# A change to a kernel

A Trainium2 kernel in Tile for eight cores. Each change is traced through the code before it is run; then its result is given, and at the end why.

## The reference

~~~python
import numpy as np
import jax
import jax.numpy as jnp
def _softmax(x, axis=-1):
    return jax.nn.softmax(x, axis=axis)
def _gelu(x):
    return jax.nn.gelu(x, approximate=True)
def _silu(x):
    return jax.nn.silu(x)
def _sigmoid(x):
    return jax.nn.sigmoid(x)
def _layernorm(x, axis=-1, eps=1e-05):
    m = jnp.mean(x, axis=axis, keepdims=True)
    v = jnp.var(x, axis=axis, keepdims=True)
    return (x - m) / jnp.sqrt(v + eps)
def _scatter_add(tgt, idx, src, axis=0):
    return tgt.at[idx].add(src)
def _segment_sum(src, seg, n):
    return jax.ops.segment_sum(src, seg, n)
kernel_name = 'mk_recurrent_d1_jaxref_r8_c8ed87'
def setup_float32(seed: int=0):
    np.random.seed(seed)
    _w = jnp.asarray
    def _L0_attn_setup():
        import jax, jax.numpy as jnp
        import numpy as np
        EMBED = 512
        H = 32
        KV = 8
        D = EMBED // H
        REP = H // KV
        def _rope(t, cos, sin):
            t = t.reshape(*t.shape[:-1], 2, D // 2)
            t1, t2 = (t[..., 0, :], t[..., 1, :])
            return jnp.concatenate([t1 * cos - t2 * sin, t1 * sin + t2 * cos], axis=-1)
        key = jax.random.key(0)
        ks = jax.random.split(key, 7)
        B, S = (1, 256)
        x = jax.random.normal(ks[0], (B, S, EMBED), dtype=jnp.float32)
        wq = jax.random.normal(ks[1], (EMBED, EMBED), dtype=jnp.float32) * 0.02
        bq = jax.random.normal(ks[2], (EMBED,), dtype=jnp.float32) * 0.02
        wk = jax.random.normal(ks[3], (EMBED, KV * D), dtype=jnp.float32) * 0.02
        bk = jax.random.normal(ks[4], (KV * D,), dtype=jnp.float32) * 0.02
        wv = jax.random.normal(ks[5], (EMBED, KV * D), dtype=jnp.float32) * 0.02
        bv = jax.random.normal(ks[6], (KV * D,), dtype=jnp.float32) * 0.02
        return {'x': x, 'wq': wq, 'bq': bq, 'wk': wk, 'bk': bk, 'wv': wv, 'bv': bv}
    _L0_attn_in = _L0_attn_setup()
    def _L0_ffn_setup():
        import jax, jax.numpy as jnp
        import numpy as np
        C_CLAMP = 0.5
        EPS = 1e-06
        key = jax.random.key(0)
        ks = jax.random.split(key, 6)
        B_, S, D, O, R, E = (4, 256, 512, 512, 16, 8)
        x = jax.random.normal(ks[0], (B_, S, D), dtype=jnp.float32)
        W = jax.random.normal(ks[1], (O, D), dtype=jnp.float32) * (1.0 / np.sqrt(D))
        b = jax.random.normal(ks[2], (O,), dtype=jnp.float32) * 0.01
        A = jax.random.normal(ks[3], (E, D, R), dtype=jnp.float32) * (1.0 / np.sqrt(D))
        Bm = jax.random.normal(ks[4], (E, R, O), dtype=jnp.float32) * (1.0 / np.sqrt(R))
        p_scores = jax.random.uniform(ks[5], (E,), dtype=jnp.float32)
        return {'x': x, 'W': W, 'b': b, 'A': A, 'B': Bm, 'p_scores': p_scores}
    _L0_ffn_in = _L0_ffn_setup()
    _d = {'L0_attn_x': _L0_attn_in['x'], 'L0_attn_wq': _L0_attn_in['wq'], 'L0_attn_bq': _L0_attn_in['bq'], 'L0_attn_wk': _L0_attn_in['wk'], 'L0_attn_bk': _L0_attn_in['bk'], 'L0_attn_wv': _L0_attn_in['wv'], 'L0_attn_bv': _L0_attn_in['bv'], 'L0_ffn_W': _L0_ffn_in['W'], 'L0_ffn_b': _L0_ffn_in['b'], 'L0_ffn_A': _L0_ffn_in['A'], 'L0_ffn_B': _L0_ffn_in['B'], 'L0_ffn_p_scores': _L0_ffn_in['p_scores']}
    _x0 = _d['L0_attn_x']
    _d['L0_attn_x'] = jax.random.normal(jax.random.fold_in(jax.random.key(0), 1), (1, 1024, 512), dtype=_x0.dtype)
    del _x0
    return _d
def reference_float32(L0_attn_x, L0_attn_wq, L0_attn_bq, L0_attn_wk, L0_attn_bk, L0_attn_wv, L0_attn_bv, L0_ffn_W, L0_ffn_b, L0_ffn_A, L0_ffn_B, L0_ffn_p_scores):
    def _L0_attn_ref(x, wq, bq, wk, bk, wv, bv):
        import jax, jax.numpy as jnp
        import numpy as np
        EMBED = 512
        H = 32
        KV = 8
        D = EMBED // H
        REP = H // KV
        def _rope(t, cos, sin):
            t = t.reshape(*t.shape[:-1], 2, D // 2)
            t1, t2 = (t[..., 0, :], t[..., 1, :])
            return jnp.concatenate([t1 * cos - t2 * sin, t1 * sin + t2 * cos], axis=-1)
        B, S, E = x.shape
        xq = (x @ wq + bq).reshape(B, S, H, D)
        xk = (x @ wk + bk).reshape(B, S, KV, D)
        xv = (x @ wv + bv).reshape(B, S, KV, D)
        inv_freq = 1.0 / 10000.0 ** (jnp.arange(0, D, 2, dtype=jnp.float32) / D)
        ang = jnp.arange(S, dtype=jnp.float32)[:, None] * inv_freq[None, :]
        cos, sin = (jnp.cos(ang)[:, None, :], jnp.sin(ang)[:, None, :])
        q = _rope(xq, cos, sin)
        k = _rope(xk, cos, sin)
        k = jnp.repeat(k, REP, axis=2)
        v = jnp.repeat(xv, REP, axis=2)
        scores = jnp.einsum('bqhd,bkhd->bhqk', q, k) / jnp.sqrt(jnp.float32(D))
        probs = jax.nn.softmax(scores.astype(jnp.float32), axis=-1)
        out = jnp.einsum('bhqk,bkhd->bqhd', probs, v).reshape(B, S, E)
        return out
    def _L0_ffn_ref(x, W, b, A, B, p_scores):
        import jax, jax.numpy as jnp
        import numpy as np
        C_CLAMP = 0.5
        EPS = 1e-06
        z = jnp.einsum('bsd,od->bso', x, W) + b
        u = jnp.einsum('bsd,edr->ebsr', x, A)
        m = jnp.einsum('ebsr,ero,e->bso', u, B, p_scores)
        norm_z = jnp.linalg.norm(z, axis=-1, keepdims=True)
        norm_m = jnp.linalg.norm(m, axis=-1, keepdims=True)
        gamma = jnp.minimum(C_CLAMP * norm_z / (norm_m + EPS), 1.0)
        return z + gamma * m
    x = L0_attn_x
    xn = _layernorm(x, axis=-1)
    s = _L0_attn_ref(xn, L0_attn_wq, L0_attn_bq, L0_attn_wk, L0_attn_bk, L0_attn_wv, L0_attn_bv)
    g = _silu(_L0_ffn_ref(xn, L0_ffn_W, L0_ffn_b, L0_ffn_A, L0_ffn_B, L0_ffn_p_scores))
    x = x + s * g
    return x
_drawn_inputs = setup_float32
def setup_float32(seed=0):
    import zlib
    import numpy as np
    out = dict(_drawn_inputs(seed))
    spreads = {}
    factors = {'L0_attn_wq': 8.0,
     'L0_attn_bq': 8.0,
     'L0_attn_wk': 8.0,
     'L0_attn_bk': 8.0,
     'L0_attn_wv': 4.183,
     'L0_ffn_W': 2.852,
     'L0_ffn_b': 25.559,
     'L0_ffn_A': 5.79,
     'L0_ffn_B': 5.755,
     'L0_ffn_p_scores': 8.0,
     'L0_attn_bv': 4.493}
    for name, (base, spread) in spreads.items():
        noise = np.random.default_rng([zlib.crc32(name.encode()), seed]).standard_normal(out[name].shape)
        drawn = base * np.exp(spread * noise) if base else spread * noise
        out[name] = jnp.asarray(drawn.astype(out[name].dtype))
    for name, factor in factors.items():
        out[name] = (out[name] * factor).astype(out[name].dtype)
    return out
def setup_inputs():
    return {k: jnp.asarray(v).astype(jnp.bfloat16) for k, v in setup_float32(0).items()}
def reference(**inputs):
    out = reference_float32(**{k: v.astype(jnp.float32) for k, v in inputs.items()})
    return jax.tree.map(lambda v: v.astype(jnp.bfloat16), out)
~~~

## The kernel

This version passes the check below.

~~~python
import contextlib
import numpy as np
import concourse.bass as bass
from concourse import mybir
from concourse.replica_groups import get_cc_xor_peer_info
F32, BF, FH, I32 = mybir.dt.float32, mybir.dt.bfloat16, mybir.dt.float16, mybir.dt.int32
ALU = mybir.AluOpType
ACTF = mybir.ActivationFunctionType
ET = mybir.EngineType
SHIFT = 55.0
L_MIN, L_MAX = 1024 * float(np.exp(-70.0)), float(np.exp(75.0))
def input_shard_spec():
    return {}
def rope_tables():
    inv = 1.0 / 10000.0 ** (np.arange(0, 16, 2, dtype=np.float32) / 16)
    ang = np.arange(1024, dtype=np.float32)[None, :] * inv[:, None]
    c8, s8 = np.cos(ang), np.sin(ang)
    cs = np.concatenate([c8, c8, -s8, s8]).astype(np.float16)
    return np.tile(cs, (4, 2)), np.ascontiguousarray(cs.T)
def kernel(tc, ins, outs):
    nc = tc.nc
    ins = {k: v[tuple([slice(None)] * len(v.shape))] for k, v in ins.items()}
    x = ins["L0_attn_x"][0]
    out = outs[0][0]
    wq, bq, wk, bk, wv, bv = (ins["L0_attn_" + n] for n in ("wq", "bq", "wk", "bk", "wv", "bv"))
    W, b, A, Bm, ps = (ins["L0_ffn_" + n] for n in ("W", "b", "A", "B", "p_scores"))
    ktab_np, qtab_np = rope_tables()
    ktab_d = nc.inline_tensor(ktab_np, name="ktab")
    qtab_d = nc.inline_tensor(qtab_np, name="qtab")
    id_d = nc.inline_tensor(np.eye(128, dtype=np.float16), name="idh")
    id32_d = nc.inline_tensor(np.eye(128, dtype=np.float32), name="idf")
    with contextlib.ExitStack() as es:
        cst = es.enter_context(tc.sbuf_pool(name="cst", bufs=1))
        wrk = es.enter_context(tc.sbuf_pool(name="wrk", bufs=3))
        pp = es.enter_context(tc.sbuf_pool(name="pp", bufs=6))
        psS = es.enter_context(tc.psum_pool(name="psS", bufs=2))
        psA = es.enter_context(tc.psum_pool(name="psA", bufs=1))
        psW = es.enter_context(tc.psum_pool(name="psW", bufs=2))
        es.enter_context(tc.manual_schedule(engines={ET.PE, ET.Activation, ET.DVE, ET.Pool, ET.SP}))
        def sb(shape, dt, name):
            return cst.tile(shape, dt, name=name)
        xs = [sb([128, 512], BF, f"x{j}") for j in range(8)]
        ktab = sb([128, 1024], FH, "ktab_s")
        qtab = sb([128, 32], FH, "qtab_s")
        idh = sb([128, 128], FH, "idh_s")
        idf = sb([128, 128], F32, "idf_s")
        wk_r = sb([128, 4, 128], BF, "wk_r")
        wv_r = sb([128, 4, 128], BF, "wv_r")
        wq_r = sb([128, 4, 512], BF, "wq_r")
        bqb = sb([1, 512], BF, "bqb")
        bfb = sb([128, 512], BF, "bfb")
        bkr = sb([1, 128], BF, "bkr")
        bvb = sb([128, 128], BF, "bvb")
        WT = sb([128, 4, 512], BF, "WT")
        A_r = sb([128, 4, 8, 16], BF, "A_r")
        B_r = sb([128, 512], BF, "B_r")
        p_c = sb([128, 1], BF, "p_c")
        wq_v = wq.rearrange("(c p) n -> p c n", p=128)
        def arms():
            for arm in tc.SwitchCoreId([ET.SP], n=128):
                rank = arm.logical % 8
                def lx(j):
                    g = (rank + j) % 8
                    nc.sync.dma_start(out=xs[j][:], in_=x[g * 128:(g + 1) * 128, :])
                yield rank * 128, lx
        nc.scalar.preload_act_table_set("abs_reciprocal_sqrt_and_small")
        for o, lx in arms():
            lx(0)
            lx(1)
        nc.scalar.dma_start(out=idh[:], in_=id_d[:, :])
        nc.scalar.dma_start(out=wk_r[:], in_=wk.rearrange("(c p) n -> p c n", p=128))
        for o, lx in arms():
            nc.sync.dma_start(out=qtab[:], in_=qtab_d[o:o + 128, :])
            nc.sync.dma_start(out=ktab[:, 0:128], in_=ktab_d[:, o:o + 128])
        nc.scalar.dma_start(out=wq_r[:, :, 0:256], in_=wq_v[:, :, 0:256])
        nc.scalar.dma_start(out=wq_r[:, :, 256:512], in_=wq_v[:, :, 256:512])
        tc.no_sync_barrier()
        for o, lx in arms():
            lx(2)
            lx(3)
            nc.sync.dma_start(out=wv_r[:], in_=wv.rearrange("(c p) n -> p c n", p=128))
            nc.sync.dma_start(out=ktab[:, 128:1024], in_=ktab_d[:, o + 128:o + 1024])
        nc.sync.dma_start_transpose(out=WT[:], in_=W)
        for o, lx in arms():
            for j in range(4, 8):
                lx(j)
        nc.sync.dma_start(out=bfb[:], in_=b.unsqueeze(0).broadcast_to([128, 512]))
        for c in range(4):
            nc.sync.dma_start(out=A_r[:, c], in_=A[:, c * 128:(c + 1) * 128, :].rearrange("e p r -> p e r"))
        nc.sync.dma_start(out=B_r[:], in_=Bm.rearrange("e r o -> (e r) o"))
        nc.sync.dma_start(out=p_c[:], in_=ps.unsqueeze(1).broadcast_to([8, 16]).unsqueeze(2))
        nc.sync.dma_start(out=idf[:], in_=id32_d[:, :])
        nc.sync.dma_start(out=bvb[:], in_=bv.unsqueeze(0).broadcast_to([128, 128]))
        warm = sb([128, 512], BF, "warm")
        nc.gpsimd.memset(warm[:], 0.0)
        ones = sb([1, 128], FH, "ones")
        nc.gpsimd.memset(ones[:], 1.0)
        nc.gpsimd.dma_start(out=bqb[:], in_=bq.unsqueeze(0))
        nc.gpsimd.dma_start(out=bkr[:], in_=bk.unsqueeze(0))
        vaug = sb([128, 8, 8, 32], BF, "vaug")
        nc.gpsimd.memset(vaug[:, :, :, 16:32], 0.0)
        nc.gpsimd.memset(vaug[:, :, :, 16:17], 1.0)
        bkx = sb([1, 2, 4, 2, 16], BF, "bkx")
        dst, src = bkx[:].rearrange("p f j u d -> p (f j) u d"), bkr[:].rearrange("p (g d) -> p g d", d=16)
        nc.gpsimd.tensor_copy(out=dst[:, :, 0, :], in_=src)
        for h in range(2):
            nc.gpsimd.tensor_copy(out=dst[:, :, 1, h * 8:h * 8 + 8], in_=src[:, :, 8 - h * 8:16 - h * 8])
        Sb, Pb = {}, {}
        for i in range(2):
            Sb[i] = psS.tile([128, 2, 512], F32, name="S")
        def dummy(n, cols=512):
            for i in range(n):
                nc.tensor.matmul(Sb[1][:, 1, 0:cols], lhsT=warm[:, 0:128], rhs=warm[:, 0:cols], start=True, stop=True)
        def dummy2(n):
            d = psW.tile([128, 512], F32, name="dmy", tag="w")
            for i in range(n):
                nc.tensor.matmul(d[:], lhsT=warm[:, 0:128], rhs=warm[:], start=True, stop=True)
        dummy(7)
        wkx = sb([128, 4, 2, 4, 2, 16], BF, "wkx")
        def expand(eng, dst, src):
            eng(out=dst[:, :, 0, :], in_=src)
            for h in range(2):
                eng(out=dst[:, :, 1, h * 8:h * 8 + 8], in_=src[:, :, 8 - h * 8:16 - h * 8])
        def act_copy(out, in_):
            nc.scalar.activation(out=out, in_=in_, func=ACTF.Identity)
        khat = sb([128, 2, 1024], FH, "khat")
        xnT = [sb([128, 4, 128], FH, f"xnT{j}") for j in range(8)]
        xn = [sb([128, 512], FH, f"xn{j}") for j in range(8)]
        mv = sb([128, 8, 2], F32, "mv")
        lv = sb([128, 1], F32, "lv")
        rs = sb([128, 8], F32, "rs")
        nb = sb([128, 1], F32, "nb")
        epsb = sb([128, 1], F32, "epsb")
        shb = sb([128, 1], F32, "shb")
        nc.vector.memset(epsb[:], 1e-5)
        half = sb([128, 3], F32, "half")
        nc.vector.memset(half[:, 0:1], -0.5)
        nc.vector.memset(half[:, 1:3], 0.5)
        nc.vector.memset(shb[:], -SHIFT)
        def stats(j):
            st = wrk.tile([128, 6], F32, name="st")
            nc.vector.bn_stats(out=st[:], in_=xs[j][:])
            nc.vector.bn_aggr(out=mv[:, j], in_=st[:])
        def rstd0():
            nc.scalar.activation(out=rs[:, 0:1], in_=mv[:, 0, 1:2], func=ACTF.Abs_reciprocal_sqrt, bias=epsb[:])
        sts = {}
        def bn1(j):
            sts[j] = wrk.tile([128, 6], F32, name="st")
            nc.vector.bn_stats(out=sts[j][:], in_=xs[j][:])
        def LNs(j):
            bn1(j)
            bn2(j)
        def bn2(j):
            nc.vector.bn_aggr(out=mv[:, j], in_=sts[j][:])
            rsd(j)
        def rsd(j):
            nc.gpsimd.tensor_scalar(out=mv[:, j, 1:2], in0=mv[:, j, 1:2], scalar1=1e-5, scalar2=None, op0=ALU.add)
            nc.gpsimd.tensor_tensor(out=rs[:, j:j + 1], in0=mv[:, j, 1:2], in1=half[:, 0:1], op=ALU.pow)
        def norm(j):
            nc.vector.tensor_scalar(out=xn[j][:], in0=xs[j][:], scalar1=mv[:, j, 0:1], scalar2=rs[:, j:j + 1],
                                    op0=ALU.subtract, op1=ALU.mult)
        def norm_act(j):
            nc.gpsimd.tensor_scalar(out=nb[:], in0=mv[:, j, 0:1], scalar1=rs[:, j:j + 1], scalar2=-1.0,
                                    op0=ALU.mult, op1=ALU.mult)
            nc.scalar.activation(out=xn[j][:], in_=xs[j][:], func=ACTF.Identity, scale=rs[:, j:j + 1], bias=nb[:])
        def TD(j):
            nc.sync.dma_start_transpose(out=xnT[j][:], in_=xn[j][:])
        def T0():
            tp = psW.tile([128, 4, 128], FH, name="tp", tag="w")
            for c in range(4):
                nc.tensor.transpose(tp[:, c, :], xn[0][:, c * 128:(c + 1) * 128], idh[:])
            qbias(0, qp)
            for h in range(2):
                nc.vector.tensor_copy(out=xnT[0][:, 2 * h:2 * h + 2], in_=tp[:, 2 * h:2 * h + 2])
                qmm(0, qp, (2 * h, 2 * h + 1))
        def T(j, act=False):
            tp = psW.tile([128, 4, 128], FH, name="tp", tag="w")
            for c in range(4):
                nc.tensor.transpose(tp[:, c, :], xn[j][:, c * 128:(c + 1) * 128], idh[:])
            (act_copy if act else nc.vector.tensor_copy)(out=xnT[j][:], in_=tp[:])
        def Kmm(j, kp, halves=(0, 1)):
            for f in halves:
                for c in range(4):
                    nc.tensor.matmul(kp[:, f, :], lhsT=wkx[:, c, f].rearrange("p j u d -> p (j u d)"),
                                     rhs=xnT[j][:, c, :], start=c == 0, stop=c == 3)
        def Kev(j, kp, halves=(0, 1)):
            for f in halves:
                nc.vector.scalar_tensor_tensor(out=khat[:, f, j * 128:(j + 1) * 128], in0=kp[:, f], scalar=bkc[:, f:f + 1],
                                               in1=ktab[:, j * 128:(j + 1) * 128], op0=ALU.add, op1=ALU.mult)
        def K(j, f):
            kp = psW.tile([128, 2, 128], F32, name="kp", tag="w")
            Kmm(j, kp, (f,))
            Kev(j, kp, (f,))
        def V(j, act=False, vp=None):
            if vp is None:
                vp = psW.tile([128, 128], F32, name="vp", tag="w")
            Vmm(j, vp)
            Vev(j, act_copy if act else nc.vector.tensor_copy, vp)
        def Vmm(j, vp):
            for c in range(4):
                nc.tensor.matmul(vp[:], lhsT=xnT[j][:, c, :], rhs=wv_r[:, c, :], start=c == 0, stop=c == 3)
        def Vev(j, eng, vp):
            eng(out=vaug[:, j, :, 0:16], in_=vp[:].rearrange("p (g d) -> p g d", d=16))
        qz = sb([128, 2, 2, 4, 128], FH, "qz")
        mask = sb([128, 2], F32, "mask")
        nc.vector.memset(mask[:], 0.0)
        for g in range(4):
            nc.vector.memset(mask[32 * g:32 * g + 32, g % 2:g % 2 + 1], 1.0)
        qr = sb([128, 2, 4, 4, 2, 2, 8], FH, "qr")
        def qbias(f, qp):
            nc.tensor.matmul(qp[f][:], lhsT=ones[:], rhs=bqb[:, f * 256:(f + 1) * 256],
                             start=True, stop=False)
        def qmm(f, qp, cs=range(4)):
            for c in cs:
                nc.tensor.matmul(qp[f][:], lhsT=xnT[0][:, c, :], rhs=wq_r[:, c, f * 256:(f + 1) * 256],
                                 start=False, stop=c == 3)
        def qrope(f, qp):
            qv = qp[f][:].rearrange("p (j r d) -> p j r d", j=4, d=16)
            t1 = wrk.tile([128, 4, 4, 16], FH, name="t1")
            t2 = wrk.tile([128, 4, 4, 16], FH, name="t2")
            cosb = qtab[:, 0:16].unsqueeze(1).unsqueeze(1).broadcast_to([128, 4, 4, 16])
            nc.vector.tensor_tensor(out=t1[:].rearrange("p r j d -> p j r d"), in0=qv, in1=cosb, op=ALU.mult)
            t2v = t2[:].rearrange("p r j d -> p j r d")
            for h in range(2):
                sinb = qtab[:, 16 + h * 8:24 + h * 8].unsqueeze(1).unsqueeze(1).broadcast_to([128, 4, 4, 8])
                nc.vector.tensor_tensor(out=t2v[:, :, :, h * 8:h * 8 + 8], in0=qv[:, :, :, 8 - h * 8:16 - h * 8], in1=sinb, op=ALU.mult)
            return t1, t2
        def qadd(f, t1, t2):
            a1, a2 = (t[:].rearrange("p r j d -> p (r j) d").unsqueeze(2).broadcast_to([128, 16, 2, 16]) for t in (t1, t2))
            nc.vector.tensor_tensor(out=qr[:, f].rearrange("p r j u h e -> p (r j) u (h e)"), in0=a1, in1=a2, op=ALU.add)
        qts = {}
        def qT(f, pool, tag):
            qt = qts[f] = pool.tile([128, 4, 128], FH, name=f"qt{f}", tag=tag)
            for r in range(4):
                nc.tensor.transpose(qt[:, r, :], qr[:, f, r].rearrange("p j u h e -> p (j u h e)"), idh[:])
        def qTc(f, jjs=(0, 1)):
            for jj in jjs:
                nc.vector.tensor_scalar(out=qz[:, f, jj], in0=qts[f][:], scalar1=mask[:, jj:jj + 1], scalar2=None, op0=ALU.mult)
        order = [(0, 0), (1, 0), (0, 1), (1, 1)] + [(j, f) for j in range(2, 6) for f in range(2)] + [(6, 0), (7, 0)]
        units = [(j, f, jj) for j, f in order for jj in range(2)] + [(j, 1, jj) for jj in range(2) for j in (6, 7)]
        acc = {}
        def QK(i):
            j, f, jj = units[i]
            if i > 1:
                Sb[i] = psS.tile([128, 2, 512], F32, name="S")
            S = Sb[i]
            for u in range(2):
                nc.tensor.matmul(S[:, u, :], lhsT=khat[64 * u:64 * u + 64, f, j * 128:(j + 1) * 128],
                                 rhs=qz[64 * u:64 * u + 64, f, jj].rearrange("p r q -> p (r q)"),
                                 start=True, stop=True, tile_position=(64 * u, 0))
        def EXP(i):
            P = Pb[i] = pp.tile([128, 2, 512], BF, name="P")
            nc.scalar.activation(out=P[:], in_=Sb[i][:], func=ACTF.Exp, scale=0.25, bias=-SHIFT)
        npv = [0, 0]
        def PV(i):
            j, f, jj = units[i]
            if f not in acc:
                acc[f] = psA.tile([128, 4, 4, 32], F32, name=f"acc{f}", tag=f"a{f}")
            for u in range(2):
                for r in range(4):
                    k = npv[f]
                    o = Tl[:, u, r, :] if i >= 30 else acc[f][:, jj + 2 * u, r, 0:17]
                    nc.tensor.matmul(o, lhsT=Pb[i][:, u, r * 128:(r + 1) * 128], rhs=vaug[:, j, f * 4 + jj + 2 * u, 0:17],
                                     start=k == 0, stop=k == 127 or (f == 1 and k == 111))
                    npv[f] += 1
        g_t = sb([128, 512], F32, "g_t")
        xg = sb([128, 512], F32, "xg")
        z = sb([128, 512], F32, "z")
        m = sb([128, 512], F32, "m")
        uT = sb([128, 128], FH, "uT")
        def zmm(k):
            nc.tensor.matmul(zt[:], lhsT=xnT[0][:, k, :], rhs=WT[:, k, :], start=k == 0, stop=k == 3)
        def zev():
            nc.vector.tensor_tensor(out=z[:], in0=zt[:], in1=bfb[:], op=ALU.add)
        def ffu():
            up = psW.tile([128, 128], F32, name="up", tag="w")
            for c in range(4):
                nc.tensor.matmul(up[:], lhsT=A_r[:, c].rearrange("p e r -> p (e r)"), rhs=xnT[0][:, c, :],
                                 start=c == 0, stop=c == 3)
            nc.vector.tensor_scalar(out=uT[:], in0=up[:], scalar1=p_c[:], scalar2=None, op0=ALU.mult)
        def ffm():
            mp = psW.tile([128, 512], F32, name="mp", tag="w")
            nc.tensor.matmul(mp[:], lhsT=uT[:], rhs=B_r[:], start=True, stop=True)
            nc.vector.tensor_copy(out=m[:], in_=mp[:])
        fs = {}
        n2 = sb([128, 2], F32, "n2")
        nr = sb([128, 2], F32, "nr")
        def ffsq(src, col, k, eng=nc.vector):
            junk = wrk.tile([128, 512], F32, name="junk")
            eng.scalar_tensor_tensor(out=junk[:], in0=src[:], scalar=k, in1=src[:], op0=ALU.mult, op1=ALU.mult,
                                           accum_out=n2[:, col:col + 1])
        def ffn2():
            nc.gpsimd.tensor_tensor(out=nr[:], in0=n2[:], in1=half[:, 1:3], op=ALU.pow)
        def ffn3():
            gm = sb([128, 1], F32, "gm")
            nc.vector.tensor_scalar(out=gm[:], in0=nr[:, 1:2], scalar1=1e-6, scalar2=None, op0=ALU.add)
            nc.vector.reciprocal(out=gm[:], in_=gm[:])
            nc.vector.tensor_scalar(out=gm[:], in0=gm[:], scalar1=nr[:, 0:1], scalar2=1.0, op0=ALU.mult, op1=ALU.min)
            h = fs["h"] = sb([128, 512], F32, "h")
            nc.vector.scalar_tensor_tensor(out=h[:], in0=m[:], scalar=gm[:], in1=z[:], op0=ALU.mult, op1=ALU.add)
        def ffn4():
            e = fs["e"] = sb([128, 512], F32, "e")
            nc.scalar.activation(out=e[:], in_=fs["h"][:], func=ACTF.Exp, scale=-1.0)
        def ffr(k):
            sl = slice(k * 64, (k + 1) * 64)
            e = fs["e"]
            if k == 0:
                nc.vector.tensor_scalar(out=e[:], in0=e[:], scalar1=1.0, scalar2=None, op0=ALU.add)
            nc.vector.reciprocal(out=e[:, sl], in_=e[:, sl])
            if k % 2:
                ffn5(k // 2)
        def ffn5(q):
            e, h = fs["e"], fs["h"]
            sl = slice(q * 128, (q + 1) * 128)
            nc.gpsimd.tensor_tensor(out=g_t[:, sl], in0=h[:, sl], in1=e[:, sl], op=ALU.mult)
            gv = g_t[:, sl].rearrange("p (g r d) -> p g r d", r=4, d=16)
            bb = bvb[:, q * 32:(q + 1) * 32].rearrange("p (g d) -> p g d", d=16).unsqueeze(2).broadcast_to([128, 2, 4, 16])
            xv = xg[:, sl].rearrange("p (g r d) -> p g r d", r=4, d=16)
            nc.gpsimd.tensor_tensor(out=xv, in0=gv, in1=bb, op=ALU.mult)
            nc.gpsimd.tensor_tensor(out=xg[:, sl], in0=xg[:, sl], in1=xs[0][:, sl], op=ALU.add)
        ob = [sb([128, 256 + 6 * f], BF, f"ob{f}") for f in range(2)]
        rcv = [sb([128, 7, 256 + 6 * f], BF, f"rcv{f}") for f in range(2)]
        def accv(f, jj):
            v = acc[f][:].rearrange("q (u j) r e -> q u j r e", j=2)
            return v[:, :, jj]
        def piece(f, jj=None, src=None, k=None):
            n = 4 if jj is None else 2
            if src is None:
                src = acc[f][:] if jj is None else accv(f, jj)
            def cols(t):
                t = t[:, f * 256:(f + 1) * 256] if t.shape[1] == 512 else t
                if jj is None:
                    return t.rearrange("q (g c) -> q g c", g=4)
                return t.rearrange("q (u j c) -> q u j c", u=2, j=2)[:, :, jj]
            rc = wrk.tile([128, n, 4], F32, name=f"rc{n}")
            nc.vector.reciprocal(out=rc[:].unsqueeze(3), in_=src[:, :, :, 16:17])
            s = wrk.tile([128, n, 4, 16], F32, name=f"s{n}")
            s2 = s[:].rearrange("q j r d -> q j (r d)")
            nc.vector.tensor_tensor(out=s[:], in0=src[:, :, :, 0:16],
                                    in1=cols(g_t[:]).rearrange("q j (r d) -> q j r d", r=4), op=ALU.mult)
            l = src[:, :, :, 16:17]
            c = wrk.tile([128, n, 4], F32, name=f"lc{n}")
            nc.vector.tensor_scalar(out=c[:].unsqueeze(3), in0=l, scalar1=L_MAX, scalar2=L_MIN, op0=ALU.min, op1=ALU.max)
            nc.vector.tensor_tensor(out=s[:], in0=s[:], in1=rc[:].unsqueeze(3).broadcast_to([128, n, 4, 16]), op=ALU.mult)
            nc.vector.scalar_tensor_tensor(out=c[:].unsqueeze(3), in0=c[:].unsqueeze(3), scalar=1.0, in1=l, op0=ALU.mult,
                                           op1=ALU.not_equal, accum_out=fl[:, k:k + 1])
            nc.vector.tensor_tensor(out=cols(ob[f][:, 0:256]), in0=s2, in1=cols(xg[:]), op=ALU.add)
        def peers(arm):
            rank = arm.logical % 8
            return [get_cc_xor_peer_info(arm.logical - rank + r, r) for r in range(1, 8)]
        def gather(k, tcc, dst, src):
            for arm in tc.SwitchCoreId([ET.Pool], n=128):
                rank = arm.logical % 8
                if rank == 0:
                    tcc.wait_entry_barrier(synchronizes=[dst[:]])
                    tcc.wait_inc(tcc.sems[k], sum(p.peer_dma_mask.bit_count() for p in peers(arm)), acquire=[dst[:]])
                else:
                    p = get_cc_xor_peer_info(arm.logical, rank)
                    tcc.remote_dma(dst[:, rank - 1, :], src[:], remote_sem=tcc.sems[k], pid=p.peer_pid,
                                   routing_id=p.peer_routing_id, dma_engine_mask=p.peer_dma_mask)
        def store(cols, src, dst):
            nc.sync.dma_start(out=out[0:128, cols], in_=src)
            nc.sync.dma_start(out=out[128:1024, cols].rearrange("(s p) c -> p s c", p=128), in_=dst)
        def send(f, tcc):
            gather(f, tcc, rcv[f], ob[f])
            for arm in tc.SwitchCoreId([ET.SP], n=128):
                if arm.logical % 8 == 0:
                    store(slice(f * 256, (f + 1) * 256), ob[f][:, 0:256], rcv[f][:, :, 0:256])
        fl = ob[1][:, 256:262].bitcast(F32)
        nc.gpsimd.memset(rcv[1][:, :, 256:262], 0.0)
        ones32 = sb([128, 128], F32, "ones32")
        nc.gpsimd.memset(ones32[:], 1.0)
        obD = sb([128, 512], BF, "obD")
        rcvD = sb([128, 7, 512], BF, "rcvD")
        def exact():
            SA = sb([128, 2, 4, 4, 17], F32, "SA")
            for f in range(2):
                for jj in range(2):
                    for u in range(2):
                        for r in range(4):
                            g = jj + 2 * u
                            S = psS.tile([128, 2, 512], F32, name="S")
                            for h in range(2):
                                nc.tensor.matmul(S[:, h, :], lhsT=qz[64 * u:64 * u + 64, f, jj, r, :],
                                                 rhs=khat[64 * u:64 * u + 64, f, h * 512:(h + 1) * 512],
                                                 start=True, stop=True, tile_position=(64 * u, 0))
                            nm = wrk.tile([128, 1], F32, name="nm")
                            nc.vector.tensor_reduce(out=nm[:], in_=S[:].rearrange("q h k -> q (h k)"), op=ALU.max,
                                                    axis=mybir.AxisListType.X)
                            nc.vector.tensor_scalar(out=nm[:], in0=nm[:], scalar1=-0.25, scalar2=None, op0=ALU.mult)
                            P = wrk.tile([128, 1024], FH, name="Px")
                            nc.scalar.activation(out=P[:], in_=S[:].rearrange("q h k -> q (h k)"), func=ACTF.Exp, scale=0.25,
                                                 bias=nm[:])
                            pt = psW.tile([128, 8, 128], FH, name="pt", tag="w")
                            for j in range(8):
                                nc.tensor.transpose(pt[:, j, :], P[:, j * 128:(j + 1) * 128], idh[:])
                            ps = wrk.tile([128, 8, 128], FH, name="ps")
                            nc.vector.tensor_copy(out=ps[:], in_=pt[:])
                            o = psA.tile([128, 17], F32, name="o", tag=f"a{r % 2}")
                            for j in range(8):
                                nc.tensor.matmul(o[:], lhsT=ps[:, j, :], rhs=vaug[:, j, f * 4 + g, 0:17],
                                                 start=j == 0, stop=j == 7)
                            nc.vector.tensor_copy(out=SA[:, f, g, r, :], in_=o[:])
            rx = sb([128, 32], F32, "rx")
            sx = sb([128, 32, 16], F32, "sx")
            sv = SA[:].rearrange("q f g r e -> q (f g r) e")
            s2 = sx[:].rearrange("q h d -> q (h d)")
            nc.vector.reciprocal(out=rx[:].unsqueeze(2), in_=sv[:, :, 16:17])
            nc.vector.tensor_tensor(out=sx[:], in0=sv[:, :, 0:16], in1=rx[:].unsqueeze(2).broadcast_to([128, 32, 16]), op=ALU.mult)
            nc.vector.tensor_tensor(out=s2, in0=s2, in1=g_t[:], op=ALU.mult)
            nc.vector.tensor_tensor(out=obD[:], in0=s2, in1=xg[:], op=ALU.add)
        ft = sb([128, 32], F32, "ft")
        nc.gpsimd.memset(ft[:], 0.0)
        def check_range(tcc):
            X = mybir.AxisListType.X
            for f in range(2):
                act_copy(obD[:, f * 256:(f + 1) * 256], ob[f][:, 0:256])
            fp = psA.tile([128, 3], F32, name="fp", tag="a0")
            nc.tensor.matmul(fp[:], lhsT=ones32[:], rhs=fl, start=True, stop=True)
            w = sb([128, 1], F32, "w")
            nc.vector.tensor_reduce(out=w[:], in_=fp[:], op=ALU.add, axis=X)
            bad = nc.values_load(w[0:1, :].bitcast(I32), engines=[ET.PE, ET.Activation, ET.DVE])
            with tc.If(bad != 0, preferred_fallthrough_block=False):
                exact()
            gather(2, tcc, rcvD, obD)
            fT = sb([128, 32], F32, "fT")
            fr = sb([128, 1], F32, "fr")
            fq = sb([1, 5], F32, "fq")
            t = sb([1, 1], F32, "t")
            nc.vector.tensor_copy(out=fq[:, 4:5], in_=w[0:1, :])
            nc.vector.tensor_reduce(out=ft[:, 0:1], in_=rcv[1][:, :, 256:262].bitcast(F32), op=ALU.add, axis=mybir.AxisListType.XY)
            nc.vector.transpose(out=fT[:], in_=ft[:])
            nc.vector.tensor_reduce(out=fr[:], in_=fT[:], op=ALU.add, axis=X)
            for k in range(4):
                nc.vector.tensor_copy(out=fq[:, k:k + 1], in_=fr[32 * k:32 * k + 1, :])
            nc.vector.tensor_reduce(out=t[:], in_=fq[:], op=ALU.add, axis=X)
            t = t[:].bitcast(I32)
            for arm in tc.SwitchCoreId([ET.SP], n=128):
                if arm.logical % 8 == 0:
                    tot = nc.values_load(t, engines=[ET.SP])
                    with tc.If(tot != 0, preferred_fallthrough_block=False):
                        store(slice(0, 512), obD[:], rcvD[:])
        qp = [psA.tile([128, 256], F32, name=f"qp{f}", tag=f"a{f}") for f in range(2)]
        stats(0)
        rstd0()
        norm(0)
        expand(act_copy, wkx[:].rearrange("p c f j u d -> p (c f j) u d"), wk_r[:].rearrange("p c (g d) -> p (c g) d", d=16))
        LNs(1)
        bkp = Sb[0][:, 0, 0:2]
        for f in range(2):
            nc.tensor.matmul(bkp[:, f:f + 1], lhsT=bkx[:, f].rearrange("p j u d -> p (j u d)"), rhs=ones[:, 0:1],
                             start=True, stop=True)
        bkc = sb([128, 2], F32, "bkc")
        act_copy(bkc[:], bkp)
        nc.scalar.preload_act_table_set("natural_log_exp_and_others")
        T0()
        norm_act(1)
        kp0 = Sb[0][:, 1, 0:256].rearrange("p (f n) -> p f n", f=2)
        Kmm(0, kp0)
        t0 = qrope(0, qp)
        qadd(0, *t0)
        qbias(1, qp)
        qmm(1, qp)
        qT(0, psA, "a0")
        T(1, act=True)
        V(0, act=True, vp=Sb[1][:, 0, 0:128])
        Kev(0, kp0)
        qTc(0)
        QK(0)
        kp1 = [psW.tile([128, 2, 128], F32, name="kp", tag="w") for f in range(2)]
        Kmm(1, kp1[0], (0,))
        t1 = qrope(1, qp)
        Kev(1, kp1[0], (0,))
        QK(1)
        Kmm(1, kp1[1], (1,))
        EXP(0)
        qadd(1, *t1)
        QK(2)
        Kev(1, kp1[1], (1,))
        vp1 = psA.tile([128, 512], F32, name="vp1", tag="a0")[:, 0:128]
        Vmm(1, vp1)
        qT(1, psW, "w")
        EXP(1)
        bn1(2)
        qTc(1, (0,))
        bn2(2)
        Vev(1, nc.vector.tensor_copy, vp1)
        qTc(1, (1,))
        QK(3)
        zt = psA.tile([128, 512], F32, name="zt", tag="a1")
        zmm(0)
        zmm(1)
        norm(2)
        LNs(3)
        pieces = {}
        def at(i, *fns):
            pieces.setdefault(i, []).extend(fns)
        at(2, lambda: zmm(2))
        at(3, lambda: T(2), lambda: norm(3), lambda: TD(3))
        for j, u0, uv, u1 in ((2, 4, 7, 6), (3, 8, 11, 10), (4, 12, 15, 14), (5, 16, 19, 18), (6, 20, 23, 24), (7, 22, 26, 25)):
            at(u0, lambda j=j: K(j, 0))
            at(u1, lambda j=j: K(j, 1))
            at(uv, lambda j=j: V(j))
        at(5, lambda: zmm(3), zev)
        at(6, lambda: LNs(4))
        at(7, lambda: norm(4), lambda: TD(4))
        at(8, lambda: LNs(5))
        at(9, ffu, lambda: ffsq(z, 0, 0.25))
        at(10, lambda: norm(5), lambda: TD(5))
        at(11, lambda: LNs(6))
        at(12, lambda: norm(6), lambda: TD(6))
        at(13, ffm)
        at(14, lambda: ffsq(m, 1, 1.0), ffn2)
        at(15, lambda: LNs(7))
        at(16, ffn3)
        at(17, lambda: norm(7), lambda: TD(7))
        at(20, ffn4)
        for i, u in enumerate((20, 21, 21, 22, 22, 23, 24, 25)):
            at(u, lambda i=i: ffr(i))
        for i in (28, 29):
            at(i, lambda: dummy2(1))
        at(27, lambda: piece(0, k=0))
        lag = {2: [0], 3: [1], 4: [2], 5: [3], **{i: [i - 3] for i in range(7, 13)}, **{i: [i - 3] for i in range(13, 17)}, 17: [14, 15],
               **{i: [i - 2] for i in range(18, 21)}, 21: [19, 20], **{i: [i - 1] for i in range(22, 27)}, 27: [26, 27], **{i: [i] for i in range(28, 32)}}
        def unit(i):
            if i > 1:
                EXP(i)
            if 4 <= i + 2 < 32:
                QK(i + 2)
            for k in lag.get(i, []):
                PV(k)
            for fn in pieces.get(i, []):
                fn()
        for i in range(20):
            unit(i)
        with tc.collective(replica_groups=[list(range(8))], shared_outs=[rcv[0][:], rcv[1][:], rcvD[:]], sems=3) as tcc:
            for i in range(20, 32):
                unit(i)
                if i == 27:
                    send(0, tcc)
                if i == 29:
                    TS = sb([128, 2, 4, 17], F32, "TS")
                    nc.vector.tensor_copy(out=TS[:], in_=accv(1, 1)[:, :, :, 0:17])
                    piece(1, 0, k=1)
                    Tl = psW.tile([128, 2, 4, 17], F32, name="Tl", tag="w")
                    nc.tensor.matmul(Tl[:].rearrange("q u r e -> q (u r e)"), lhsT=idf[:],
                                     rhs=TS[:].rearrange("q u r e -> q (u r e)"), start=True, stop=False)
            piece(1, 1, Tl[:], k=2)
            send(1, tcc)
            check_range(tcc)
~~~

## The check

Each version is built for the chip and then run in the instruction-level simulator with its race detector on. The run must end, and the outputs must be finite and agree with the reference within bounds. A version can fail by a data race, a semaphore race, a deadlock, NaN or inf, wrong values, a read of memory that it has not written, or a refusal by the build. The simulator fills memory that was never written with NaN and refuses most reads of bytes that still belong to an earlier tile. Tile gives a tile its slot at its first write; tiles of one tag take their slots in the order in which the code first writes them, while other ready work may be reordered; a deadlock over slots is found when the kernel is built.

## Change 1, to the kernel above

~~~diff
--- before.py
+++ after.py
@@ -318,11 +318,18 @@
             xv = xg[:, sl].rearrange("p (g r d) -> p g r d", r=4, d=16)
             nc.gpsimd.tensor_tensor(out=xv, in0=gv, in1=bb, op=ALU.mult)
             nc.gpsimd.tensor_tensor(out=xg[:, sl], in0=xg[:, sl], in1=xs[0][:, sl], op=ALU.add)
-        ob = [sb([128, 256 + 6 * f], BF, f"ob{f}") for f in range(2)]
-        rcv = [sb([128, 7, 256 + 6 * f], BF, f"rcv{f}") for f in range(2)]
+        ob = [sb([128, 256 + 4 * f], BF, f"ob{f}") for f in range(2)]
+        rcv = [sb([128, 7, 256 + 4 * f], BF, f"rcv{f}") for f in range(2)]
         def accv(f, jj):
             v = acc[f][:].rearrange("q (u j) r e -> q u j r e", j=2)
             return v[:, :, jj]
+        fl32 = sb([128, 4], F32, "fl32")
+        fl = fl32[:]
+        def sums(l, rc):
+            for i, (v, k) in enumerate(((l, 0.5 / L_MAX), (rc[:].unsqueeze(3), 0.5 * L_MIN))):
+                junk = wrk.tile([128, 2, 4, 1], F32, name=f"lj{i}")
+                nc.scalar.activation(out=junk[:], in_=v, func=ACTF.Identity, scale=k, accum_out=fl[:, 2 + i:3 + i])
+            nc.gpsimd.tensor_copy(out=ob[1][:, 256:260], in_=fl)
         def piece(f, jj=None, src=None, k=None):
             n = 4 if jj is None else 2
             if src is None:
@@ -339,11 +346,15 @@
             nc.vector.tensor_tensor(out=s[:], in0=src[:, :, :, 0:16],
                                     in1=cols(g_t[:]).rearrange("q j (r d) -> q j r d", r=4), op=ALU.mult)
             l = src[:, :, :, 16:17]
+            if k == 2:
+                sums(l, rc)
             c = wrk.tile([128, n, 4], F32, name=f"lc{n}")
-            nc.vector.tensor_scalar(out=c[:].unsqueeze(3), in0=l, scalar1=L_MAX, scalar2=L_MIN, op0=ALU.min, op1=ALU.max)
+            if k < 2:
+                nc.vector.tensor_scalar(out=c[:].unsqueeze(3), in0=l, scalar1=L_MAX, scalar2=L_MIN, op0=ALU.min, op1=ALU.max)
             nc.vector.tensor_tensor(out=s[:], in0=s[:], in1=rc[:].unsqueeze(3).broadcast_to([128, n, 4, 16]), op=ALU.mult)
-            nc.vector.scalar_tensor_tensor(out=c[:].unsqueeze(3), in0=c[:].unsqueeze(3), scalar=1.0, in1=l, op0=ALU.mult,
-                                           op1=ALU.not_equal, accum_out=fl[:, k:k + 1])
+            if k < 2:
+                nc.vector.scalar_tensor_tensor(out=c[:].unsqueeze(3), in0=c[:].unsqueeze(3), scalar=1.0, in1=l, op0=ALU.mult,
+                                               op1=ALU.not_equal, accum_out=fl[:, k:k + 1])
             nc.vector.tensor_tensor(out=cols(ob[f][:, 0:256]), in0=s2, in1=cols(xg[:]), op=ALU.add)
         def peers(arm):
             rank = arm.logical % 8
@@ -366,8 +377,7 @@
             for arm in tc.SwitchCoreId([ET.SP], n=128):
                 if arm.logical % 8 == 0:
                     store(slice(f * 256, (f + 1) * 256), ob[f][:, 0:256], rcv[f][:, :, 0:256])
-        fl = ob[1][:, 256:262].bitcast(F32)
-        nc.gpsimd.memset(rcv[1][:, :, 256:262], 0.0)
+        nc.gpsimd.memset(rcv[1][:, :, 256:260], 0.0)
         ones32 = sb([128, 128], F32, "ones32")
         nc.gpsimd.memset(ones32[:], 1.0)
         obD = sb([128, 512], BF, "obD")
@@ -415,10 +425,13 @@
             X = mybir.AxisListType.X
             for f in range(2):
                 act_copy(obD[:, f * 256:(f + 1) * 256], ob[f][:, 0:256])
-            fp = psA.tile([128, 3], F32, name="fp", tag="a0")
-            nc.tensor.matmul(fp[:], lhsT=ones32[:], rhs=fl, start=True, stop=True)
+            fp = psA.tile([128, 4], F32, name="fp", tag="a0")
+            fk = sb([128, 4], F32, "fk")
+            nc.vector.tensor_scalar(out=fk[:], in0=fl, scalar1=0.5, scalar2=None, op0=ALU.is_le)
+            nc.tensor.matmul(fp[:], lhsT=ones32[:], rhs=fk[:], start=True, stop=True)
             w = sb([128, 1], F32, "w")
             nc.vector.tensor_reduce(out=w[:], in_=fp[:], op=ALU.add, axis=X)
+            nc.vector.tensor_scalar(out=w[:], in0=w[:], scalar1=-512.0, scalar2=None, op0=ALU.add)
             bad = nc.values_load(w[0:1, :].bitcast(I32), engines=[ET.PE, ET.Activation, ET.DVE])
             with tc.If(bad != 0, preferred_fallthrough_block=False):
                 exact()
@@ -428,7 +441,9 @@
             fq = sb([1, 5], F32, "fq")
             t = sb([1, 1], F32, "t")
             nc.vector.tensor_copy(out=fq[:, 4:5], in_=w[0:1, :])
-            nc.vector.tensor_reduce(out=ft[:, 0:1], in_=rcv[1][:, :, 256:262].bitcast(F32), op=ALU.add, axis=mybir.AxisListType.XY)
+            fg = sb([128, 7, 4], F32, "fg")
+            nc.vector.tensor_scalar(out=fg[:], in0=rcv[1][:, :, 256:260], scalar1=0.5, scalar2=None, op0=ALU.is_gt)
+            nc.vector.tensor_reduce(out=ft[:, 0:1], in_=fg[:], op=ALU.add, axis=mybir.AxisListType.XY)
             nc.vector.transpose(out=fT[:], in_=ft[:])
             nc.vector.tensor_reduce(out=fr[:], in_=fT[:], op=ALU.add, axis=X)
             for k in range(4):
~~~

### Trace

1. The diff, in order.
 - `ob[1]` shrinks from 262 to 260 BF columns (524 to 520 bytes), and `rcv[1]` rows shrink likewise. `ob[0]` and `rcv[0]` stay at 256.
 - `fl` becomes a separate F32 tile `fl32` of [128, 4], no longer a bitcast of the `ob[1]` tail.
 - `sums` is new: two ACT activations with `accum_out` into columns 2 and 3, `wrk` tags `lj0` and `lj1`, then a Pool copy into `ob[1][:, 256:260]`.
 - `piece` calls `sums` when k is 2 and skips the clamp and compare there.
 - The `rcv[1]` memset covers 256:260.
 - `check_range` gets `fp` [128, 4] on tag `a0`, `fk`, an add of -512 and `fg` [128, 7, 4]. No semaphore or wait line changes.

2. Are all four columns of `fl32` written before they are read? Nothing clears the tile. Calls in code order: `piece(0, k=0)` at i=27 has k<2, so `accum_out=fl[:, 0:1]`. `piece(1, 0, k=1)` at i=29 writes column 1. `piece(1, 1, Tl[:], k=2)` enters `sums`: i=0 writes `fl[:, 2:3]`, i=1 writes `fl[:, 3:4]`. Only after these does `nc.gpsimd.tensor_copy(out=ob[1][:, 256:260], in_=fl)` read all four. The later reader, `fk`, is in `check_range`. Every column has one writer, ahead of both readers.

3. Shapes in `sums`. With `src=Tl[:]`, of shape [128, 2, 4, 17], `l` is [128, 2, 4, 1]. `rc` has n=2, so `rc[:].unsqueeze(3)` is [128, 2, 4, 1], the same as `junk`. The `k` in the loop is local to `sums` and does not disturb `piece`'s k. ACT may read PSUM and SBUF, and every output is F32 in SBUF. The function is Identity, already used by `act_copy` after the last table preload, so no missing table entry arises. The accumulator has a dtype of F32.

4. Does ACT's read of `Tl` collide with DVE's reads in that bank? The Trainium skill's PSUM page says two engines on one bank and quadrant at once raise an error, reads included. DVE order in this piece: reciprocal of `src[:, :, :, 16:17]`, then the multiply reading `src[:, :, :, 0:16]`. ACT's first activation comes next in the code, and it is the same tensor, for which Tile orders two engines on one bank. After it, DVE's remaining instructions read `s`, `rc` and `xg`, not `Tl`, because the clamp and compare that read `l` are skipped for k=2. The second activation reads `rc` in SBUF, which DVE reads too; two reads do no harm. PE's last write to `Tl` is `PV(31)`, ahead of all of this. No unordered pair appears.

5. The tile `c` for k=2 is created and never written. A slot is given at first write, so it takes none. `lv = sb([128, 1], F32, "lv")` likewise has no access anywhere in the code. A later `lc2` user does not exist, so no slot wait hangs on it.

6. Could the new Pool copy close a cycle? On rank 0, Pool first handles `send(0)`: it waits for the seven peers' `rcv[0]` data. The peers' `remote_dma` of `ob[0]` needs their `piece(0)` at i=27, which needs nothing from rank 0's later Pool work. Then Pool reaches the copy, which waits for ACT's two activations. ACT waits for `Tl` (PE after `EXP(31)`, already earlier on ACT) and for `rc` from DVE. DVE in this piece does not wait for Pool's copy. Next Pool does `gather(1)`, and of the Pool copies peers' sends need only their own. The chain has no back edge.

7. Is the tail of `ob[1]` complete at the send? `remote_dma` reads `src[:]`, 260 columns: 0:256 come from the two DVE `piece(1, ...)` calls (u pairs for jj=0 and jj=1) and 256:260 from Pool. Eight Q7 cores write the copy, and the Trainium skill's GPSIMD page warns that program order alone does not join them; Tile tracks this as a write followed by a DMA read and puts the wait. The destination `dst[:, rank - 1, :]` is 260 wide as well, with indices 0 to 6 for ranks 1 to 7. On ranks other than 0 the `rcv[1]` tail holds the memset zeros, still the very span 256:260 that is read later.

8. Numbers of the local check. `L_MAX` is e^75, about 3.7e32, so the scale 0.5/L_MAX is about 1.3e-33, a normal fp32 value. 0.5*L_MIN is 512*e^-70, about 2e-28. Do ordinary rows stay below 0.5? With factor 8, q and k entries have a spread near 3.6, scores/4 near 13; a row's largest value runs from roughly 15 for a short q to 80 for a long one. Then l lies between about e^-40 and e^25. The sum of 8 l times 1.3e-33 is negligible, and the sum of 8 reciprocals, at most about e^42, times 2e-28 is near 1e-9. Products underflowing toward 0 are harmless. Columns 0 and 1 are counts of rows out of range, 0 here.

9. So `fk` is 1 in all 4 columns. `fp` is a ones32 product over 128 partitions: 128 in each column, all exact. The reduce gives 512, and 512 + (-512.0) is +0.0, bits zero. The constant agrees: 4 x 128 = 512. `bad != 0` is false, so `exact` is skipped. Were column counts 1 or more, `is_le` 0.5 would give 0 and w would be nonzero; a NaN also fails `is_le`.

10. Rank 0's total. `fg` is `rcv[1][:, :, 256:260] > 0.5`, BF in, F32 out, shape [128, 7, 4], matching the slice. All flags are 0 or tiny in BF, so `fg` is 0; the XY reduce gives 0 into `ft[:, 0:1]`, whose other columns are memset. Transpose, `fr` and `fq[:, 0:4]` give 0, and `fq[:, 4:5]` copies w after the -512 add, in DVE code order. `t` is 0 bits and the final overwrite is skipped. A peer's NaN flag would escape `is_gt`, but finite l never produces one here.

11. Is the read of `rcv[1]` ordered after the remote writes? It follows `wait_inc(..., acquire=[dst[:]])` in `gather(1)`, with the whole tile named, and the DVE read now goes through `fg` rather than the reduce. Same tile, same acquire. The memset precedes the entry barrier on that tile.

12. Remaining operands: `fp` on tag `a0` follows the release of `acc[0]`, last read in `piece(0)`; 16 bytes per partition. `fk` is F32 against `ones32` F32, so the matmul dtypes match. `fg`, `fk`, `fl32`, `lj0` and `lj1` add a few hundred bytes per partition. Names do not clash with `fT`, `fr`, `fq`, `ft`. Pool touches no PSUM: its copy reads `fl32` in SBUF.

13. Weighing. No step led to a failure. The riskiest new access is ACT's read of `l` in the `Tl` bank beside DVE, closed by the `if k < 2:` guards that leave DVE no later read of `Tl`, with Tile ordering the earlier ones. What remains is whether the builder takes `accum_out` on these 4-D activation shapes, which the printed lines do not show. The version is expected to pass.

Verdict before the run: it passes the check (chance of passing: 84 in 100).

### Result

The version passed the check.

## Why change 1 passed

A near version produced NaN or inf:

~~~text
concourse.bass_interp.WorkerFailure: Worker process crashed during simulation: 6 (exit code 1), 7 (exit code 1)
Worker 6 raised bass_rust.NonfiniteError: ob1_1760 has 3 nan elements, 0.00887784090909091%
(The other workers' errors are in this exception's `raised`, and on stderr.)
~~~

From that version to this one:

~~~diff
--- before.py
+++ after.py
@@ -319,13 +319,16 @@
             nc.gpsimd.tensor_tensor(out=xv, in0=gv, in1=bb, op=ALU.mult)
             nc.gpsimd.tensor_tensor(out=xg[:, sl], in0=xg[:, sl], in1=xs[0][:, sl], op=ALU.add)
-        ob = [sb([128, 256 + 8 * f], BF, f"ob{f}") for f in range(2)]
-        rcv = [sb([128, 7, 256 + 8 * f], BF, f"rcv{f}") for f in range(2)]
+        ob = [sb([128, 256 + 4 * f], BF, f"ob{f}") for f in range(2)]
+        rcv = [sb([128, 7, 256 + 4 * f], BF, f"rcv{f}") for f in range(2)]
         def accv(f, jj):
             v = acc[f][:].rearrange("q (u j) r e -> q u j r e", j=2)
             return v[:, :, jj]
+        fl32 = sb([128, 4], F32, "fl32")
+        fl = fl32[:]
         def sums(l, rc):
             for i, (v, k) in enumerate(((l, 0.5 / L_MAX), (rc[:].unsqueeze(3), 0.5 * L_MIN))):
                 junk = wrk.tile([128, 2, 4, 1], F32, name=f"lj{i}")
                 nc.scalar.activation(out=junk[:], in_=v, func=ACTF.Identity, scale=k, accum_out=fl[:, 2 + i:3 + i])
+            nc.gpsimd.tensor_copy(out=ob[1][:, 256:260], in_=fl)
         def piece(f, jj=None, src=None, k=None):
             n = 4 if jj is None else 2
@@ -375,6 +378,5 @@
                 if arm.logical % 8 == 0:
                     store(slice(f * 256, (f + 1) * 256), ob[f][:, 0:256], rcv[f][:, :, 0:256])
-        fl = ob[1][:, 256:264].bitcast(F32)
-        nc.gpsimd.memset(rcv[1][:, :, 256:264], 0.0)
+        nc.gpsimd.memset(rcv[1][:, :, 256:260], 0.0)
         ones32 = sb([128, 128], F32, "ones32")
         nc.gpsimd.memset(ones32[:], 1.0)
@@ -441,5 +443,5 @@
             nc.vector.tensor_copy(out=fq[:, 4:5], in_=w[0:1, :])
             fg = sb([128, 7, 4], F32, "fg")
-            nc.vector.tensor_scalar(out=fg[:], in0=rcv[1][:, :, 256:264].bitcast(F32), scalar1=0.5, scalar2=None, op0=ALU.is_gt)
+            nc.vector.tensor_scalar(out=fg[:], in0=rcv[1][:, :, 256:260], scalar1=0.5, scalar2=None, op0=ALU.is_gt)
             nc.vector.tensor_reduce(out=ft[:, 0:1], in_=fg[:], op=ALU.add, axis=mybir.AxisListType.XY)
             nc.vector.transpose(out=fT[:], in_=ft[:])
~~~

The place most open to breaking is how the flags travel in `ob[1]`. In the near version `fl = ob[1][:, 256:264].bitcast(F32)` put fp32 flags into the bytes of a BF tile. Each fp32 value then reads as two BF numbers, and the low half is arbitrary mantissa bits. When those bits make an all-ones exponent with a nonzero fraction, the BF view is NaN although the flag is finite. The message says `ob1_1760 has 3 nan elements, 0.00887784090909091%`: 3 of 33792, which is 128 x 264, so the check looked at the whole tile as BF. Likely the three are low halves in the columns that `sums` fills, since these hold arbitrary fp32 sums.

The unchanged kernel also bitcast the tail, but its flags were small integer counts from `not_equal`, whose low halves are zero; that protected it.

Here `fl32` keeps the sums in F32, and `nc.gpsimd.tensor_copy(out=ob[1][:, 256:260], in_=fl)` converts each value to one BF number, finite for a finite sum. The reader drops its bitcast too: `in0=rcv[1][:, :, 256:260]` compares BF with 0.5. The rule comes from the message and the tile's dtype in the code.

On a chip. No chip run of this version is shown, and a pass in the simulator leaves that open.

The trace in hindsight. The forecast was right, but the riskiest place named in step 13, the `Tl` bank, is not where the near version broke. Step 1 recorded that `fl` was "no longer a bitcast of the `ob[1]` tail" and no step asked what fp32 bits do when read as BF; step 7 traced the copy's width and order, step 10 its "BF in" comparison.

Step 6 is false in "On rank 0, Pool first handles `send(0)`: it waits for the seven peers' `rcv[0]` data": `wait_inc` by default executes nothing and holds no engine; later accesses of `rcv[0]` wait. The absence of a cycle stands.

Step 8's ranges for l are estimates. The pass settles step 13's doubt about `accum_out` shapes.

To carry over. When a float32 accumulator is kept by bitcast in the tail of a bf16 tile, check whether its values can have arbitrary low halves: small integer counts are safe, real-valued sums can read as bf16 NaN, while a converting copy keeps finite values of ordinary size finite.
